# A change to a kernel

A Trainium2 kernel in raw Bass. Each change is traced through the code before it is run; then its result is given, and at the end why.

## The inputs

The reference program's inputs, by name, type and shape:

~~~text
x: float32 [1024, 512]
src: int32 [16384]
dst: int32 [16384]
L0_gnn_W: float32 [512, 512]
L0_gnn_b: float32 [512]
L0_gnn_diffusion_weights: float32 [4]
L0_ffn_router_w: float32 [64, 512]
L0_ffn_bias: float32 [64]
L0_ffn_shared_w_gate: float32 [2, 256, 512]
L0_ffn_shared_w_up: float32 [2, 256, 512]
L0_ffn_shared_w_down: float32 [2, 512, 256]
L0_ffn_w_gate: float32 [64, 256, 512]
L0_ffn_w_up: float32 [64, 256, 512]
L0_ffn_w_down: float32 [64, 512, 256]
L1_gnn_wc: float32 [512, 512]
L1_gnn_wn: float32 [512, 512]
L1_gnn_bias: float32 [512]
L1_ffn_gate_w: float32 [8, 512]
L1_ffn_w1: float32 [8, 256, 512]
L1_ffn_w2: float32 [8, 512, 256]
L1_ffn_w3: float32 [8, 256, 512]
L1_ffn_sw1: float32 [256, 512]
L1_ffn_sw2: float32 [512, 256]
~~~

## The kernel

This version passes the check below. Parts that the changes do not touch are left out, as marked.

~~~python
from contextlib import ExitStack
import concourse.bass as bass
from concourse import mybir
ALU = mybir.AluOpType
ACT = mybir.ActivationFunctionType
F32 = mybir.dt.float32
F32R = mybir.dt.float32r
F16 = mybir.dt.float16
BF16 = mybir.dt.bfloat16
I32 = mybir.dt.int32
U32 = mybir.dt.uint32
X = mybir.AxisListType.X
P = 128
N = 1024
D = 512
NT = N // P
KD = D // P
NE = 16384
EC = NE // P
GROUP = 64
OHB = 16
HEAD = 5
RING = 8
STEPS = 3
OHS = NT + EC
E0 = 64
TOP = 6
CAP = N * TOP * 2 // E0
CB = CAP - P
SLOTS = E0 * CAP
F = 256
KF = F // P
GU = 2 * KD * F
WROW = GU + KF * D
SH = 2
E1 = 8
T1 = N // P + E1 - 1
EPS = 1e-5
FAR = float(1 << 20)
def build(nc, x, pairs, w0, b0, dw, rwT, rbias, sgT, suT, sdT, we0, wc, wn, b1, gwT, we1, sw1T, sw2T, out):
    xn_dram = nc.dram_tensor("xn_dram", [N, D], F32, kind="Internal").ap()
    slot_token = nc.dram_tensor("slot_token", [SLOTS, 1], F32, kind="Internal").ap()
    slot_out = nc.dram_tensor("slot_out", [SLOTS, D], F32, kind="Internal").ap()
    sorted_in = nc.dram_tensor("sorted_in", [T1 * P, D], F32, kind="Internal").ap()
    block_tot = nc.dram_tensor("block_tot", [NT, P], F32, kind="Internal").ap()
    moved = nc.dram_tensor("moved", [NE, 2], I32, kind="Internal").ap()
    sorted_out = nc.dram_tensor("sorted_out", [T1 * P, D], F32, kind="Internal").ap()
    with ExitStack() as ctx:
        def sb(name, shape, dt=F32):
            return ctx.enter_context(nc.sbuf_tensor(name, shape, dt))
        def sem(name):
            return ctx.enter_context(nc.semaphore(name))
        ps = ctx.enter_context(nc.psum_tensor("ps", [P, 8, 512], F32))
        xres = sb("xres", [P, NT, D])
        xn = sb("xn", [P, NT, D])
        with nc.sbuf_tensor("xnT", [P, KD, N], F32) as xnT:
            pass
        cur1_lo = sb("cur1_lo", [P, NT, D], F32R)
        with nc.sbuf_tensor("zone", [P, 20480], F32) as zone:
            pass
        S = sb("S", [P, NT, N], F32R)
        cur0_hi = sb("cur0_hi", [P, NT, D], F32R)
        cur0_lo = sb("cur0_lo", [P, NT, D], F32R)
        cur1_hi = sb("cur1_hi", [P, NT, D], F32R)
        cur = ((cur0_hi, cur0_lo), (cur1_hi, cur1_lo))
        mT = sb("mT", [P, NT, N], F32R)
        identr = sb("identr", [P, P], F32R)
        onesr = sb("onesr", [P, 2], F32R)
        ring = sb("ring", [P, 2, WROW])
        ident = sb("ident", [P, P])
        tri = sb("tri", [P, P], BF16)
        ones = sb("ones", [P, P], BF16)
        iota = sb("iota", [P, N], F16)
        segs = sb("segs", [P, NT * E0], BF16)
        segs8 = sb("segs8", [P, NT * E1], BF16)
# ... lines 76 to 80 left out
        b1b = sb("b1b", [P, D])
# ... lines 82 to 87 left out
        rstd = sb("rstd", [P, NT])
# ... lines 89 to 106 left out
        t1e = sb("t1e", [1, 16], I32)
# ... lines 108 to 121 left out
        small = zone[:, 17664:17920]
# ... lines 123 to 148 left out
        def table(j):
            return zone[:, 15360 + 512 * j:15872 + 512 * j]
        def by_e(t):
            return t.rearrange("p (i e) -> p i e", e=E0)
# ... lines 153 to 158 left out
        wcs = su
        s1w = zone[:, 4096:5120].rearrange("p (k n) -> p k n", k=KD)
        s2w = zone[:, 5120:6144].rearrange("p (k n) -> p k n", k=KF)
        gact = zone[:, 0:2048].rearrange("p (f n) -> p f n", f=KF)
        viol_ready, edges_final, lo_ready, lo_done, cols_done, cols_ready = [
            sem(n) for n in ("viol_ready", "edges_final", "lo_ready", "lo_done", "cols_done", "cols_ready")]
        vrow_ready, vsum_done, pairf_ready, words_ready, cnt_ready = [
            sem(n) for n in ("vrow_ready", "vsum_done", "pairf_ready", "words_ready", "cnt_ready")]
        g_dma, g_step, g_go = sem("g_dma"), sem("g_step"), sem("g_go")
        ld_x, ld_edge, ld_w0, ld_bc, ld_small = [sem(f"ld_{n}") for n in ("x", "edge", "w0", "bc", "small")]
        ld_shared, ld_c, ld_s1 = [sem(f"ld_{n}") for n in ("shared", "c", "s1")]
        const_ready = sem("const_ready")
        pool_step = sem("pool_step")
        zero_ready, zeroed = sem("zero_ready"), sem("zeroed")
        dve_step, edgef_ready = sem("dve_step"), sem("edgef_ready")
        xn_ready, tr_done, tr_evac = sem("xn_ready"), sem("tr_done"), sem("tr_evac")
        var_ready, std_ready = sem("var_ready"), sem("std_ready")
        vart_ready, stdt_ready = sem("vart_ready"), sem("stdt_ready")
        h_done, h_evac, h_hi, h_lo, h_term = [sem(n) for n in ("h_done", "h_evac", "h_hi", "h_lo", "h_term")]
# ... lines 178 to 189 left out
        xg_ready = [sem(f"xg_ready{u}") for u in range(2)]
        wgu_ready = [sem(f"wgu_ready{u}") for u in range(2)]
        wd_ready = [sem(f"wd_ready{u}") for u in range(2)]
        xt_done, xt_evac = sem("xt_done"), sem("xt_evac")
        gu_done, sil_ready, act_ready = sem("gu_done"), sem("sil_ready"), sem("act_ready")
        dn_done, oa_ready, obb_ready = sem("dn_done"), sem("oa_ready"), sem("obb_ready")
        o_stored = [sem(f"o_stored{u}") for u in range(2)]
        gat_ready = [sem(f"gat_ready{u}") for u in range(4)]
        gat_used = sem("gat_used")
        be_hi = sem("be_hi")
        be_done, be_evac, al_done, al_evac, ga_done, ga_evac = [sem(n) for n in ("be_done", "be_evac", "al_done", "al_evac", "ga_done", "ga_evac")]
        lg1_done, sel1_ready, rank1_done, t1_ready, d1i_ready = [sem(n) for n in ("lg1_done", "sel1_ready", "rank1_done", "t1_ready", "d1i_ready")]
        s1_done, s1_act, s2_done, s2_evac = [sem(n) for n in ("s1_done", "s1_act", "s2_done", "s2_evac")]
        scattered1, x1_ready = sem("scattered1"), [sem(f"x1_ready{u}") for u in range(2)]
        y1_stored = [sem(f"y1_stored{u}") for u in range(2)]
        out_ready, out_done = sem("out_ready"), sem("out_done")
        rows = lambda t: t.rearrange("(i p) d -> p i d", p=P)
        xn_rows = rows(xn_dram)
        def flags(eng, j):
            return eng.value_load(fullw[0:1, bass.ds(j, 1)], min_val=0, max_val=2 ** (RING + 2) - 1)
        H_BANKS = (2, 3, 4, 7)
        def bit(word, i):
            return (word // 2 ** i) % 2
        def by_size(eng, full, work):
            if full is None:
                work(P)
                return
            with eng.If(full > 0):
                work(CAP)
            with eng.Else():
                work(P)
        block = ctx.enter_context(nc.Block())
        @block.sync
        def _(sp):
            sp.dma_start(xres[:], rows(x)).then_inc(ld_x, 16)
            sp.dma_start(pair_i[:], pairs.rearrange("(c j) t -> c j t", j=P)).then_inc(ld_edge, 16)
            sp.dma_start(next_i[0:P - 1, :], pairs.rearrange("(c j) t -> c j t", j=P)[1:P, 0, :]).then_inc(ld_edge, 16)
            sp.dma_start(w0s, w0.rearrange("(k p) n -> p k n", p=P)).then_inc(ld_w0, 16)
            sp.dma_start(rw[:], rwT.rearrange("(k p) n -> p k n", p=P)).then_inc(ld_small, 16)
            sp.dma_start(gw[:], gwT.rearrange("(k p) n -> p k n", p=P)).then_inc(ld_small, 16)
            sp.dma_start(b0b[:], b0.partition_broadcast(P)).then_inc(ld_bc, 16)
            sp.dma_start(b1b[:], b1.partition_broadcast(P)).then_inc(ld_bc, 16)
            sp.dma_start(dwb[:], dw.partition_broadcast(P)).then_inc(ld_bc, 16)
            sp.dma_start(rb[:], rbias.partition_broadcast(P)).then_inc(ld_bc, 16)
            sp.wait_ge(zero_ready, 1)
            sp.dma_start(slot_token.rearrange("(p c) o -> p (c o)", p=P), zeros[:, 0:SLOTS // P]).then_inc(zeroed, 16)
# ... lines 236 to 239 left out
            for u in range(2):
                sp.dma_start(ring[:, u, 0:GU], we0[u, :, 0:GU]).then_inc(wgu_ready[u], 16)
                sp.dma_start(ring[:, u, GU:WROW], we0[u, :, GU:WROW]).then_inc(wd_ready[u], 16)
            sp.wait_ge(s_done, STEPS * NT)
            sp.wait_ge(s_evac, STEPS * NT)
# ... lines 245 to 253 left out
            with sp.Fori(0, E0 // 2 - 1) as g:
                e = g * 2
                for u in range(2):
                    nxt = we0[bass.ds(e + u + 2, 1)].rearrange("o p n -> p (o n)")
                    sp.wait_ge(gu_done, e + u + 1)
                    sp.dma_start(ring[:, u, 0:GU], nxt[:, 0:GU]).then_inc(wgu_ready[u], 16)
                    sp.wait_ge(dn_done, e + u + 1)
                    sp.dma_start(ring[:, u, GU:WROW], nxt[:, GU:WROW]).then_inc(wd_ready[u], 16)
            sp.wait_ge(sh_done, 2 * 4)
            sp.dma_start(wns, wn.rearrange("(k p) n -> p k n", p=P)).then_inc(ld_c, 16)
            sp.dma_start(wcs, wc.rearrange("(k p) n -> p k n", p=P)).then_inc(ld_c, 16)
            sp.wait_ge(shd_done, NT)
            sp.dma_start(s1w, sw1T.rearrange("(k p) n -> p k n", p=P)).then_inc(ld_s1, 16)
            sp.dma_start(s2w, sw2T.rearrange("(k p) n -> p k n", p=P)).then_inc(ld_s1, 16)
            sp.wait_ge(dn_done, E0)
            sp.wait_ge(t1_ready, 1)
            sp.wait_ge(scattered1, 16 * NT)
            for t in range(T1):
                u, e = t % 2, E0 + t
                ex = sp.value_load(t1e[0:1, t:t + 1], min_val=0, max_val=E1 - 1)
                own = we1[bass.ds(ex, 1)].rearrange("o p n -> p (o n)")
                if t >= 2:
                    sp.wait_ge(xt_done, e - 1)
                sp.dma_start(xg[:, u, 0:D], sorted_in[t * P:(t + 1) * P, :]).then_inc(x1_ready[u], 16)
                if t >= 2:
                    sp.wait_ge(gu_done, e - 1)
                sp.dma_start(ring[:, u, 0:GU], own[:, 0:GU]).then_inc(wgu_ready[u], 16)
                if t >= 2:
                    sp.wait_ge(dn_done, e - 1)
                sp.dma_start(ring[:, u, GU:WROW], own[:, GU:WROW]).then_inc(wd_ready[u], 16)
            for i in range(NT):
                sp.wait_ge(out_ready, i + 1)
                sp.dma_start(out[i * P:(i + 1) * P, :], xres[:, i, :]).then_inc(out_done, 16)
            sp.wait_ge(out_done, 16 * NT)
        @block.gpsimd
        def _(pool):
            steps = [0]
            def link(ins):
                steps[0] += 1
                ins.then_inc(pool_step, 1)
                pool.wait_ge(pool_step, steps[0])
# ... lines 295 to 306 left out
            pool.memset(segs[:].rearrange("p (i e) -> p i e", e=E0)[:, :, 0:1], 0.0)
            pool.memset(segs8[:].rearrange("p (i e) -> p i e", e=E1)[:, :, 0:1], 0.0).then_inc(const_ready, 1)
            pool.wait_ge(viol_ready, 1)
            bad = pool.value_load(viol[0:1, 0:1], min_val=0, max_val=NE)
            with pool.If(bad > 0):
                gs = [0]
                gd = [0]
                def done(ins):
                    gs[0] += 1
                    ins.then_inc(g_step, 1)
                    pool.wait_ge(g_step, gs[0])
                def landed(ins):
                    gd[0] += 16
                    ins.then_inc(g_dma, 16)
                    pool.wait_ge(g_dma, gd[0])
# ... lines 322 to 347 left out
                with pool.Fori(0, P) as j:
                    pool.tensor_copy(g_col, g_posi[:, bass.ds(j, 1)]).then_inc(g_step, 1)
                    pool.tensor_copy(g_pair, pair_i[:, bass.ds(j, 1), :].rearrange("p o t -> p (o t)")).then_inc(g_step, 1)
                    pool.wait_ge(g_step, j * 2 + (gs[0] + 2))
                    pool.sem_inc(g_go, 1)
                    pool.indirect_dma_start(moved, bass.IndirectOffsetOnAxis(g_col, 0), g_pair, None).then_inc(g_dma, 16)
                    pool.wait_ge(g_dma, j * 16 + (gd[0] + 16))
                    pool.sem_inc(g_go, 1)
# ... lines 356 to 359 left out
            for g in range(EC // RING):
# ... lines 361 to 363 left out
                pool.tensor_scalar(ohd[:, c, :], ohd[:, c, :], 0.0, None, ALU.is_equal).then_inc(ohd_ready, 1)
            pool.wait_ge(zeroed, 16 * (T1 + 2))
            for k in range(TOP):
                pool.wait_ge(dki_ready, k + 1)
                for i in range(NT):
                    pool.indirect_dma_start(slot_token, bass.IndirectOffsetOnAxis(dki[:, k, i:i + 1], 0), tokf[:, i:i + 1], None,
                                            bounds_check=SLOTS - 1, oob_is_err=False).then_inc(scattered, 16)
            pool.wait_ge(xn_stored, 16)
            pool.wait_ge(idx_ready, 1)
            def gather(u, e, full):
                pool.tensor_copy(colA[:, u:u + 1], idxA[:, bass.ds(e, 1)]).then_inc(col_ready, 1)
                pool.tensor_copy(colB[:, u:u + 1], idxB[:, bass.ds(e, 1)]).then_inc(col_ready, 1)
                pool.wait_ge(col_ready, (e + 1) * 2)
                pool.sem_inc(gather_go, 1)
                pool.indirect_dma_start(xg[:, u, 0:D], None, xn_dram, bass.IndirectOffsetOnAxis(colA[:, u:u + 1], 0)).then_inc(xg_ready[u], 16)
                def second(n):
                    if n > P:
                        pool.indirect_dma_start(xg[0:CB, u, D:2 * D], None, xn_dram,
                                                bass.IndirectOffsetOnAxis(colB[:, u:u + 1], 0)).then_inc(xg_ready[u], 16)
                    else:
                        pool.dma_start(xg[0:1, u, D:D + 16], xn_dram[0:1, 0:16]).then_inc(xg_ready[u], 16)
                by_size(pool, full, second)
            pool.wait_ge(full_ready, 1)
            word = flags(pool, 0)
            for i in range(RING):
                if i >= 2:
                    pool.wait_ge(xt_done, i - 1)
                gather(i % 2, i, bit(word, i))
            with pool.Fori(1, E0 // RING) as g:
                word = flags(pool, g)
                for i in range(RING):
                    pool.wait_ge(xt_done, g * RING + (i - 1))
                    gather(i % 2, g * RING + i, bit(word, i))
            for u in range(2):
                pool.wait_ge(o_stored[u], 32 * (E0 // 2))
            for j in range(NT * TOP):
                i, k = j // TOP, j % TOP
                if j >= 4:
                    pool.wait_ge(gat_used, j - 3)
                pool.indirect_dma_start(gat[:, j % 4, :], None, slot_out, bass.IndirectOffsetOnAxis(gki[:, k, i:i + 1], 0),
                                        bounds_check=SLOTS - 1, oob_is_err=False).then_inc(gat_ready[j % 4], 16)
            pool.wait_ge(d1i_ready, 1)
            for i in range(NT):
                pool.indirect_dma_start(sorted_in, bass.IndirectOffsetOnAxis(d1i[:, i:i + 1], 0), xn[:, i, :], None,
                                        bounds_check=T1 * P - 1, oob_is_err=False).then_inc(scattered1, 16)
            for u in range(2):
                pool.wait_ge(y1_stored[u], 16 * ((T1 + 1 - u) // 2))
            for i in range(NT):
                j = NT * TOP + i
                pool.wait_ge(gat_used, j - 3)
                pool.indirect_dma_start(gat[:, j % 4, :], None, sorted_out, bass.IndirectOffsetOnAxis(d1i[:, i:i + 1], 0),
                                        bounds_check=T1 * P - 1, oob_is_err=False).then_inc(gat_ready[j % 4], 16)
        @block.scalar
        def _(sc):
            def copy(o, i):
                return nc.scalar.activation(o, i, ACT.Copy)
            def evac_transposes(ln):
                if ln == 0:
                    sc.wait_ge(var_ready, 1)
                    nc.scalar.activation(rstd[:], rstd[:], ACT.Sqrt).then_inc(std_ready, 1)
                for i in range(NT):
                    if ln:
                        sc.wait_ge(vart_ready, NT * (ln - 1) + i + 1)
                        nc.scalar.activation(rstd[:, i:i + 1], rstd[:, i:i + 1], ACT.Sqrt).then_inc(stdt_ready, 1)
                    sc.wait_ge(tr_done, NT * ln + i + 1)
                    copy(xnT[:, :, i * P:(i + 1) * P], ps[:, i % 2, :].rearrange("p (k n) -> p k n", k=KD)).then_inc(tr_evac, 1)
            evac_transposes(0)
            sc.wait_ge(ld_bc, 64)
            for i in range(NT + 1):
                if i < NT:
# ... lines 434 to 448 left out
            def shared_evac(j):
                f, h = j % 4, j // 4
                sc.wait_ge(sh_done, j + 1)
                g = 4 + 2 * (j % 2)
                nc.scalar.activation(sact[:, f, h * 512:(h + 1) * 512], ps[:, g, :], ACT.Silu).then_inc(sh_sil, 1)
            sc.wait_ge(lgc_ready, 1)
            nc.scalar.activation(tmp, tmp, ACT.Exp).then_inc(ex_ready, 1)
            for j in range(8):
                shared_evac(j)
            def expert(u, e, full):
                def products(n):
                    sc.wait_ge(gu_done, e + 1)
                    nc.scalar.activation(sil[:, u, :].rearrange("p (f n) -> p f n", f=KF)[:, :, 0:n],
                                         ps[:, 2 * u, 0:KF * CAP].rearrange("p (f n) -> p f n", f=KF)[:, :, 0:n], ACT.Silu).then_inc(sil_ready, 1)
                by_size(sc, full, products)
            def expert_out(u, e, stored, full):
# ... lines 465 to 470 left out
                def second(n):
                    if n > P:
                        sc.wait_ge(obb_ready, e + 1)
                        nc.scalar.dma_start(slot_out[bass.ds(e * CAP + P, CB), :], ob[0:CB, u, D:2 * D]).then_inc(o_stored[u], 16)
                    else:
                        sc.sem_inc(o_stored[u], 16)
# ... lines 477 to 480 left out
            def step(i, e, stored, word, last=0):
                u = i % 2
                if last < 2:
                    expert(1 - u, e + 1, bit(word, i + 1))
                expert_out(u, e, stored, bit(word, i))
# ... lines 486 to 495 left out
            for i in range(NT):
                sc.wait_ge(vart_ready, NT + i + 1)
                nc.scalar.activation(rstd[:, i:i + 1], rstd[:, i:i + 1], ACT.Sqrt).then_inc(stdt_ready, 1)
                sc.wait_ge(tr_done, NT * 2 + i + 1)
                copy(xnT[:, :, i * P:(i + 1) * P], ps[:, i % 2, :].rearrange("p (k n) -> p k n", k=KD)).then_inc(tr_evac, 1)
                sc.wait_ge(be_done, i + 1)
                copy(beta_hi[:, i, :], ps[:, 2 + i % 2, :]).then_inc(be_hi, 1)
            evac_transposes(3)
            for j in range(4):
# ... lines 505 to 508 left out
            for t in range(T1):
                u, e = t % 2, E0 + t
                if t < T1 - 1:
                    expert(1 - u, e + 1, None)
                sc.wait_ge(dn_done, e + 1)
                if t >= 2:
                    sc.wait_ge(y1_stored[u], 16 * (t // 2))
                copy(ob[:, u, 0:D], ps[:, 6, :]).then_inc(oa_ready, 1)
                sc.wait_ge(oa_ready, e + 1)
                nc.scalar.dma_start(sorted_out[t * P:(t + 1) * P, :], ob[:, u, 0:D]).then_inc(y1_stored[u], 16)
        @block.vector
        def _(ve):
            v = nc.vector
            steps = [0, 0]
            def link(ins):
                steps[0] += 1
                ins.then_inc(dve_step, 1)
                ve.wait_ge(dve_step, steps[0])
            def layernorm(ln):
                for i in range(NT):
                    last = v.bn_stats(stats[:, i, :], xres[:, i, :])
                link(last)
                for i in range(NT):
                    last = v.bn_aggr(mv[:, i, :], stats[:, i, :])
                link(last)
                v.tensor_scalar(rstd[:], mv[:, :, 1], EPS, None, ALU.add).then_inc(var_ready, 1)
                ve.wait_ge(std_ready, ln + 1)
                link(v.reciprocal(rstd[:], rstd[:]))
                for i in range(NT):
                    v.tensor_scalar(xn[:, i, :], xres[:, i, :], mv[:, i, 0:1], rstd[:, i:i + 1],
                                    ALU.subtract, ALU.mult).then_inc(xn_ready, 1)
            def layernorm_tile(i):
                link(v.bn_stats(stats[:, i, :], xres[:, i, :]))
                link(v.bn_aggr(mv[:, i, :], stats[:, i, :]))
                steps[1] += 1
                v.tensor_scalar(rstd[:, i:i + 1], mv[:, i, 1:2], EPS, None, ALU.add).then_inc(vart_ready, 1)
                ve.wait_ge(stdt_ready, steps[1])
                link(v.reciprocal(rstd[:, i:i + 1], rstd[:, i:i + 1]))
                v.tensor_scalar(xn[:, i, :], xres[:, i, :], mv[:, i, 0:1], rstd[:, i:i + 1],
                                ALU.subtract, ALU.mult).then_inc(xn_ready, 1)
            def edges_to_float():
                v.tensor_copy(pair_f, pair_i[:].rearrange("c j t -> c t j"))
                link(v.tensor_scalar(blk_i, pair_i[:, :, 1], 7, None, ALU.logical_shift_right))
                link(v.tensor_copy(blk, blk_i))
            ve.wait_ge(ld_edge, 32)
            edges_to_float()
            nxt, n1, n2 = small[:, 0:1], small[:, 1:2], small[:, 2:3]
            link(v.memset(nxt, float(N)))
            link(v.tensor_copy(nxt[0:P - 1], next_i[0:P - 1, 1:2]))
            v.tensor_tensor(n1, pair_f[:, 1, P - 1:P], nxt, ALU.is_gt)
            link(v.tensor_tensor(pick[:, 0:P - 1], blk[:, 0:P - 1], blk[:, 1:P], ALU.is_gt))
            link(v.tensor_reduce(n2, pick[:, 0:P - 1], X, ALU.add))
            link(v.memset(onesf, 1.0))
            v.tensor_tensor(small[:, 3:4], n1, n2, ALU.add).then_inc(vrow_ready, 1)
            ve.wait_ge(vsum_done, 1)
            v.tensor_copy(viol[:], ps[0:1, 7, 0:1]).then_inc(viol_ready, 1)
            ve.wait_ge(ld_x, 16)
            layernorm(0)
            ve.wait_ge(const_ready, 1)
            ve.wait_ge(edges_final, 1)
            edges_to_float()
            v.tensor_scalar(diag, ident[:], blk[:, 0:1], None, ALU.mult)
            for b in range(1, NT):
                link(v.tensor_scalar(pick, blk, float(b), None, ALU.is_lt))
                link(v.tensor_reduce(small[:, 8 + b:9 + b], pick, X, ALU.add))
            v.memset(zerob, 0.0).then_inc(pairf_ready, 1)
            ve.wait_ge(cols_done, 1)
# ... lines 576 to 584 left out
            link(v.tensor_reduce(small[:, 32:48], pk, X, ALU.add))
            v.tensor_copy(words[:], small[0:1, 32:48]).then_inc(words_ready, 1)
            def evacuate_h(i):
                ve.wait_ge(h_done, i + 1)
                v.tensor_tensor(xn[:, i, :], ps[:, H_BANKS[i % 4], :], b0b[:], ALU.add).then_inc(h_evac, 1)
                if i >= 1:
                    split_h(i - 1)
            def split_h(i):
                ve.wait_ge(h_hi, i + 1)
                v.tensor_tensor(cur0_lo[:, i, :], xn[:, i, :], cur0_hi[:, i, :].bitcast(F32), ALU.subtract).then_inc(h_lo, 1)
            v.tensor_copy(identr[:], ident[:])
            v.tensor_copy(onesr[:], onesf[:, 0:2])
            ve.wait_ge(ld_bc, 64)
            for i in range(4):
                evacuate_h(i)
# ... lines 600 to 616 left out
            def onehot_src(u, h, s_):
                v.tensor_scalar(ohs[:, u, :], iota[:, h * 512:(h + 1) * 512], s_, None, ALU.is_equal).then_inc(oh_ready, 1)
# ... lines 619 to 656 left out
            def bc(t):
                return t.unsqueeze(2).broadcast_to([P, NT, E0])
            def seg_sum(o, t):
                return v.tensor_reduce(o, by_e(t), X, ALU.add)
# ... lines 661 to 688 left out
            def shared_mul(j):
                ve.wait_ge(sh_sil, j + 1)
                blk = sact[:, j % 4, j // 4 * 512:(j // 4 + 1) * 512]
                v.tensor_tensor(blk, blk, ps[:, 5 + 2 * (j % 2), :], ALU.mult).then_inc(sh_act, 1)
# ... lines 693 to 723 left out
            for i in range(NT):
                ve.wait_ge(shd_done, i + 1)
                v.scalar_tensor_tensor(xres[:, i, :], ps[:, 4 + i % 4, :], 1.0 / SH, xres[:, i, :], ALU.mult, ALU.add).then_inc(shd_evac, 1)
                if i == NT // 2 - 1:
                    ve.wait_ge(tki_tr, 1)
                    v.tensor_copy(idxA[:], ps[:, 2, 0:E0])
                    v.tensor_copy(idxB[:], ps[0:CB, 2, E0:2 * E0]).then_inc(idx_ready, 1)
            def xt_evacuate(u, e, full):
                def rows_of(n):
                    ve.wait_ge(xt_done, e + 1)
                    v.tensor_copy(xT[:, u, :].rearrange("p (b k n) -> p b k n", b=2, k=2)[:, :, :, 0:n],
                                  ps[:, 4:6, 0:2 * CAP].rearrange("p b (k n) -> p b k n", k=2)[:, :, :, 0:n]).then_inc(xt_evac, 1)
                by_size(ve, full, rows_of)
            def multiply(u, e, full):
                def products(n):
                    ve.wait_ge(sil_ready, e + 1)
                    v.tensor_tensor(act[:, u, :, 0:n], sil[:, u, :].rearrange("p (f n) -> p f n", f=KF)[:, :, 0:n],
                                    ps[:, 2 * u + 1, 0:KF * CAP].rearrange("p (f n) -> p f n", f=KF)[:, :, 0:n], ALU.mult).then_inc(act_ready, 1)
                by_size(ve, full, products)
            def second_out(u, e, stored, full):
                def rows_of(n):
                    if n > P:
                        ve.wait_ge(dn_done, e + 1)
                        if stored is not None:
                            ve.wait_ge(o_stored[u], stored)
                        v.tensor_copy(ob[0:CB, u, D:2 * D], ps[0:CB, 7, :]).then_inc(obb_ready, 1)
                    else:
                        ve.sem_inc(obb_ready, 1)
                by_size(ve, full, rows_of)
# ... lines 753 to 756 left out
            def step(i, e, stored, word, last=0):
                u = i % 2
                if last < 2:
                    multiply(1 - u, e + 1, bit(word, i + 1))
                if last < 1:
                    xt_evacuate(u, e + 2, bit(word, i + 2))
                second_out(u, e, stored, bit(word, i))
# ... lines 764 to 769 left out
            word = flags(ve, E0 // RING - 1)
            for i in range(RING):
                e = E0 - RING + i
                step(i, e, 32 * (e // 2), word, last=max(0, i - RING + 3))
            ve.wait_ge(cnt_ready, 1)
            v.reciprocal(cnt[:], cnt[:])
            def add_alpha(i):
                ve.wait_ge(al_done, i + 1)
                v.tensor_tensor(xres[:, i, :], xres[:, i, :], ps[:, 4 + i % 2, :], ALU.add).then_inc(al_evac, 1)
                ve.wait_ge(al_evac, i + 1)
                link(v.tensor_tensor(xres[:, i, :], xres[:, i, :], b1b[:], ALU.add))
            def split_beta(i):
                ve.wait_ge(be_hi, i + 1)
                v.tensor_tensor(beta_lo[:, i, :], ps[:, 2 + i % 2, :], beta_hi[:, i, :].bitcast(F32), ALU.subtract).then_inc(be_evac, 1)
            for i in range(NT):
                for k in range(TOP):
                    j = i * TOP + k
                    ve.wait_ge(gat_ready[j % 4], 16 * (j // 4 + 1))
                    if k >= 1:
                        ve.wait_ge(gat_used, j)
                    v.scalar_tensor_tensor(xres[:, i, :], gat[:, j % 4, :], gk[:, k, i:i + 1], xres[:, i, :], ALU.mult, ALU.add).then_inc(gat_used, 1)
                ve.wait_ge(gat_used, (i + 1) * TOP)
                layernorm_tile(i)
                if i >= 1:
                    split_beta(i - 1)
                    add_alpha(i - 1)
            split_beta(NT - 1)
            add_alpha(NT - 1)
            for i in range(NT):
                ve.wait_ge(ga_done, i + 1)
                v.scalar_tensor_tensor(xres[:, i, :], ps[:, 6 + i % 2, :], cnt[:, i:i + 1], xres[:, i, :], ALU.mult, ALU.add).then_inc(ga_evac, 1)
                ve.wait_ge(ga_evac, i + 1)
                layernorm_tile(i)
            W8 = NT * E1
            def t8(t):
                return t[:, 0:W8].rearrange("p (i e) -> p i e", e=E1)
            def bc8(t):
                return t.unsqueeze(2).broadcast_to([P, NT, E1])
            lg, one, cum, place = utmp[:, 0, 0:64], utmp[:, 0, 64:128], utmp[:, 0, 128:192], utmp[:, 0, 192:256]
            oneb = utmp[:, 0, 256:288].bitcast(BF16)
# ... lines 810 to 834 left out
            link(v.tensor_scalar(r1, r1, float(E1 - 1), None, ALU.min))
            v.tensor_copy(t1e[:], r1[0:1, :]).then_inc(t1_ready, 1)
            for i in range(NT):
                ve.wait_ge(s2_done, i + 1)
                v.tensor_tensor(xres[:, i, :], xres[:, i, :], ps[:, 6 + i % 2, :], ALU.add).then_inc(s2_evac, 1)
            xt_evacuate(0, E0, None)
            xt_evacuate(1, E0 + 1, None)
# ... lines 842 to 848 left out
            for i in range(NT):
                j = NT * TOP + i
                ve.wait_ge(gat_ready[j % 4], 16 * (j // 4 + 1))
                v.tensor_tensor(xres[:, i, :], xres[:, i, :], gat[:, j % 4, :], ALU.add).then_inc(out_ready, 1)
                ve.wait_ge(out_ready, i + 1)
                v.tensor_copy(red[:, 5, 0:1], red[:, 0, 0:1]).then_inc(gat_used, 1)
        @block.tensor
        def _(pe):
            t_ = nc.tensor
            def mm(o, l, r, start, stop):
                return t_.matmul(o, l, r, start=start, stop=stop)
            def tokens(k, i):
                return xnT[:, k, i * P:(i + 1) * P]
            def transpose_rows(ln, i):
                pe.wait_ge(xn_ready, NT * ln + i + 1)
                if i >= 2:
                    pe.wait_ge(tr_evac, NT * ln + i - 1)
                for k in range(KD):
                    last = t_.transpose(ps[:, i % 2, k * P:(k + 1) * P], xn[:, i, k * P:(k + 1) * P], ident[:])
                last.then_inc(tr_done, 1)
# ... lines 869 to 889 left out
            def outer(dst, src, out_, first):
                return t_.matmul(out_, dst, src, start=first, stop=False, skip_group_check=True).then_inc(oh_used, 1)
# ... lines 892 to 918 left out
                def add(o, l, r, start, stop):
                    return t_.matmul(o, l, r, start=start, stop=stop, skip_group_check=True)
# ... lines 921 to 926 left out
            def router(i):
                pe.wait_ge(s_evac, (STEPS - 1) * NT + 3)
                pe.wait_ge(tr_evac, NT + i + 1)
                for k in range(KD):
                    last = mm(ps[:, 2, i * E0:(i + 1) * E0], tokens(k, i), rw[:, k, :], k == 0, k == KD - 1)
                return last
# ... lines 933 to 952 left out
            def shared(j):
                f, h = j % 4, j // 4
                if j >= 2:
                    pe.wait_ge(sh_act, j - 1)
                for w, g in ((sg, 4 + 2 * (j % 2)), (su, 5 + 2 * (j % 2))):
                    for k in range(KD):
                        last = mm(ps[:, g, :], w[:, k, f * P:(f + 1) * P], xnT[:, k, h * 512:(h + 1) * 512], k == 0, k == KD - 1)
                last.then_inc(sh_done, 1)
# ... lines 961 to 992 left out
            pe.wait_ge(idx_ready, 1)
            def turn(u, e, n, first, full):
                pe.wait_ge((x1_ready if full is None else xg_ready)[u], n)
                if not first:
                    pe.wait_ge(xt_evac, e)
                def rows_of(n):
                    for k in range(KD):
                        o = (k % 2) * CAP
                        last = t_.transpose(ps[:, 4 + k // 2, o:o + P], xg[:, u, k * P:(k + 1) * P], ident[:])
                        if n > P:
                            last = t_.transpose(ps[:, 4 + k // 2, o + P:o + CAP], xg[0:CB, u, D + k * P:D + (k + 1) * P], ident[0:CB, 0:CB])
                    last.then_inc(xt_done, 1)
                by_size(pe, full, rows_of)
            def gate_up(u, e, n, full):
                pe.wait_ge(wgu_ready[u], n)
                pe.wait_ge(xt_evac, e + 1)
                def products(n):
                    for g in range(2):
                        for f in range(KF):
                            for k in range(KD):
                                last = mm(ps[:, 2 * u + g, f * CAP:f * CAP + n],
                                          ring[:, u, (g * KD + k) * F + f * P:(g * KD + k) * F + (f + 1) * P],
                                          xT[:, u, k * CAP:k * CAP + n], k == 0, k == KD - 1)
                    last.then_inc(gu_done, 1)
                by_size(pe, full, products)
            def down(u, e, n, first, full):
                pe.wait_ge(act_ready, e + 1)
                pe.wait_ge(wd_ready[u], n)
                if not first:
                    pe.wait_ge(oa_ready, e)
                    if full is not None:
                        pe.wait_ge(obb_ready, e)
                def products(n):
                    for o, lo, hi in ((6, 0, P), (7, P, CAP)):
                        if lo < n:
                            for f in range(KF):
                                last = mm(ps[0:hi - lo, o, :], act[:, u, f, lo:hi],
                                          ring[:, u, GU + f * D:GU + (f + 1) * D], f == 0, f == KF - 1)
                    last.then_inc(dn_done, 1)
                by_size(pe, full, products)
            pe.wait_ge(full_ready, 1)
            word = flags(pe, 0)
            turn(0, 0, 32, True, bit(word, 0))
            turn(1, 1, 32, False, bit(word, 1))
            gate_up(0, 0, 16, bit(word, 0))
            def step(i, e, gu_n, turn_n, down_n, word, first=False, last=0):
                u = i % 2
                if last < 2:
                    gate_up(1 - u, e + 1, gu_n, bit(word, i + 1))
                if last < 1:
                    turn(u, e + 2, turn_n, False, bit(word, i + 2))
                down(u, e, down_n, first, bit(word, i))
# ... lines 1045 to 1057 left out
            for i in range(NT):
# ... lines 1059 to 1065 left out
                if i >= 2:
                    pe.wait_ge(al_evac, i - 1)
                for k in range(KD):
                    last = mm(ps[:, 4 + i % 2, :], tokens(k, i), wcs[:, k, :], k == 0, k == KD - 1)
                last.then_inc(al_done, 1)
            pe.wait_ge(be_evac, NT)
            for i in range(NT):
                if i >= 2:
                    pe.wait_ge(ga_evac, i - 1)
                for b in range(NT):
                    for part, beta in enumerate((beta_hi, beta_lo)):
                        last = mm(ps[:, 6 + i % 2, :], mT[:, b, i * P:(i + 1) * P], beta[:, b, :], b + part == 0, b + part == NT)
                last.then_inc(ga_done, 1)
                if i >= 1:
                    transpose_rows(3, i - 1)
# ... lines 1081 to 1086 left out
            pe.wait_ge(ld_s1, 32)
            pe.wait_ge(al_evac, NT)
            for j in range(4):
                f, h = j % 2, j // 2
# ... lines 1091 to 1104 left out
            pe.wait_ge(s1_act, 4)
            pe.wait_ge(ga_evac, NT)
            for i in range(NT):
                if i >= 2:
                    pe.wait_ge(s2_evac, i - 1)
                for f in range(KF):
                    last = mm(ps[:, 6 + i % 2, :], gact[:, f, i * P:(i + 1) * P], s2w[:, f, :], f == 0, f == KF - 1)
                last.then_inc(s2_done, 1)
            pe.wait_ge(s2_evac, NT)
            uses = E0 // 2
            turn(0, E0, 16, False, None)
            turn(1, E0 + 1, 16, False, None)
            gate_up(0, E0, 16 * (uses + 1), None)
            for t in range(T1):
                u, e = t % 2, E0 + t
                if t < T1 - 1:
                    gate_up(1 - u, e + 1, 16 * (uses + (t + 1) // 2 + 1), None)
                if t < T1 - 2:
                    turn(u, e + 2, 16 * (t // 2 + 2), False, None)
                down(u, e, 16 * (uses + t // 2 + 1), False, None)
def kernel(**inputs):
    import numpy as np
    import concourse.bacc as bacc
    from concourse.bass_utils import run_bass_kernel_spmd
    a = {k: np.asarray(v) for k, v in inputs.items()}
    def chunked(w):
        e, k, m = w.shape
        return w.reshape(e, k // P, P, m).transpose(0, 2, 1, 3).reshape(e, P, -1)
    def turned(w):
        return w.transpose(0, 2, 1)
    arrays = {
        "x": a["x"],
        "pairs": np.stack([a["src"], a["dst"]], axis=1),
        "w0": a["L0_gnn_W"], "b0": a["L0_gnn_b"], "dw": a["L0_gnn_diffusion_weights"],
        "rwT": a["L0_ffn_router_w"].T, "rbias": a["L0_ffn_bias"],
        "sgT": a["L0_ffn_shared_w_gate"].reshape(SH * F, D).T,
        "suT": a["L0_ffn_shared_w_up"].reshape(SH * F, D).T,
        "sdT": turned(a["L0_ffn_shared_w_down"]).reshape(SH * F, D),
        "we0": np.concatenate([chunked(turned(a["L0_ffn_w_gate"])), chunked(turned(a["L0_ffn_w_up"])),
                               chunked(turned(a["L0_ffn_w_down"]))], axis=2),
        "wc": a["L1_gnn_wc"], "wn": a["L1_gnn_wn"], "b1": a["L1_gnn_bias"],
        "gwT": a["L1_ffn_gate_w"].T,
        "we1": np.concatenate([chunked(turned(a["L1_ffn_w1"])), chunked(turned(a["L1_ffn_w3"])),
                               chunked(turned(a["L1_ffn_w2"]))], axis=2),
        "sw1T": a["L1_ffn_sw1"].T, "sw2T": a["L1_ffn_sw2"].T,
    }
    arrays = {f"in_{k}": np.ascontiguousarray(v) for k, v in arrays.items()}
    nc = bacc.Bacc("TRN2", target_bir_lowering=False, num_devices=1)
    args = [nc.dram_tensor(k, v.shape, mybir.dt.from_np(v.dtype), kind="ExternalInput").ap() for k, v in arrays.items()]
    args.append(nc.dram_tensor("out", (N, D), F32, kind="ExternalOutput").ap())
    build(nc, *args)
    r = run_bass_kernel_spmd(nc, [arrays], core_ids=[0])
    return r.results[0]["out"]
~~~

## The check

Each version is built for the chip and then run in the instruction-level simulator with its race detector on. The run must end, and the outputs must be finite and agree with the reference within bounds. A version can fail by a data race, a semaphore race, a deadlock, NaN or inf, wrong values, a read of memory that it has not written, or a refusal by the build. The simulator fills memory that was never written with NaN and refuses most reads of bytes that still belong to an earlier tile. The race detector takes semaphore waits and drains, with what follows from them, as order. Queue order serves between TensorE's matmuls and transposes, except in the row-tile case below; on another engine it does not order a compute instruction's write after an earlier compute instruction's read, whatever the distance. It also counts as data races, when nothing orders them, two engines on one PSUM bank and 32-partition quadrant, reads included; two matmuls from different row tiles of one tiling mode into one bank and quadrant; and two Pool instructions in which different Q7 cores both read or both write the same 16 partitions, the cores being counted from each operand's start partition. A wait on an engine's compute instruction covers its earlier compute instructions. Most reads of SBUF or PSUM bytes last written under another tensor's name are refused, padding included.

## Change 1, to the kernel above

~~~diff
--- before.py
+++ after.py
@@ -63,6 +63,8 @@
         cur0_lo = sb("cur0_lo", [P, NT, D], F32R)
         cur1_hi = sb("cur1_hi", [P, NT, D], F32R)
         cur = ((cur0_hi, cur0_lo), (cur1_hi, cur1_lo))
+        with nc.sbuf_tensor("spare", [P, 2, WROW], F32) as spare:
+            pass
         mT = sb("mT", [P, NT, N], F32R)
         identr = sb("identr", [P, P], F32R)
         onesr = sb("onesr", [P, 2], F32R)
@@ -196,11 +198,12 @@
         o_stored = [sem(f"o_stored{u}") for u in range(2)]
         gat_ready = [sem(f"gat_ready{u}") for u in range(4)]
         gat_used = sem("gat_used")
-        be_hi = sem("be_hi")
+        be_hi, bias_added = sem("be_hi"), sem("bias_added")
         be_done, be_evac, al_done, al_evac, ga_done, ga_evac = [sem(n) for n in ("be_done", "be_evac", "al_done", "al_evac", "ga_done", "ga_evac")]
         lg1_done, sel1_ready, rank1_done, t1_ready, d1i_ready = [sem(n) for n in ("lg1_done", "sel1_ready", "rank1_done", "t1_ready", "d1i_ready")]
         s1_done, s1_act, s2_done, s2_evac = [sem(n) for n in ("s1_done", "s1_act", "s2_done", "s2_evac")]
         scattered1, x1_ready = sem("scattered1"), [sem(f"x1_ready{u}") for u in range(2)]
+        w1_ready = [sem(f"w1_ready{u}") for u in range(4)]
         y1_stored = [sem(f"y1_stored{u}") for u in range(2)]
         out_ready, out_done = sem("out_ready"), sem("out_done")
         rows = lambda t: t.rearrange("(i p) d -> p i d", p=P)
@@ -208,6 +211,8 @@
         def flags(eng, j):
             return eng.value_load(fullw[0:1, bass.ds(j, 1)], min_val=0, max_val=2 ** (RING + 2) - 1)
         H_BANKS = (2, 3, 4, 7)
+        def tile_buffer(t):
+            return (ring, spare)[t % 4 // 2][:, t % 2, :]
         def bit(word, i):
             return (word // 2 ** i) % 2
         def by_size(eng, full, work):
@@ -221,7 +226,8 @@
         block = ctx.enter_context(nc.Block())
         @block.sync
         def _(sp):
-            sp.dma_start(xres[:], rows(x)).then_inc(ld_x, 16)
+            for h in range(2):
+                sp.dma_start(xres[:, h * 4:(h + 1) * 4, :], rows(x)[:, h * 4:(h + 1) * 4, :]).then_inc(ld_x, 16)
             sp.dma_start(pair_i[:], pairs.rearrange("(c j) t -> c j t", j=P)).then_inc(ld_edge, 16)
             sp.dma_start(next_i[0:P - 1, :], pairs.rearrange("(c j) t -> c j t", j=P)[1:P, 0, :]).then_inc(ld_edge, 16)
             sp.dma_start(w0s, w0.rearrange("(k p) n -> p k n", p=P)).then_inc(ld_w0, 16)
@@ -265,22 +271,24 @@
             sp.wait_ge(shd_done, NT)
             sp.dma_start(s1w, sw1T.rearrange("(k p) n -> p k n", p=P)).then_inc(ld_s1, 16)
             sp.dma_start(s2w, sw2T.rearrange("(k p) n -> p k n", p=P)).then_inc(ld_s1, 16)
+            def tile_weights(t):
+                ex = sp.value_load(t1e[0:1, t:t + 1], min_val=0, max_val=E1 - 1)
+                if t >= 4:
+                    sp.wait_ge(dn_done, E0 + t - 3)
+                sp.dma_start(tile_buffer(t), we1[bass.ds(ex, 1)].rearrange("o p n -> p (o n)")).then_inc(w1_ready[t % 4], 16)
             sp.wait_ge(dn_done, E0)
+            sp.wait_ge(ga_done, NT)
             sp.wait_ge(t1_ready, 1)
+            tile_weights(0)
+            tile_weights(1)
             sp.wait_ge(scattered1, 16 * NT)
             for t in range(T1):
-                u, e = t % 2, E0 + t
-                ex = sp.value_load(t1e[0:1, t:t + 1], min_val=0, max_val=E1 - 1)
-                own = we1[bass.ds(ex, 1)].rearrange("o p n -> p (o n)")
+                u = t % 2
                 if t >= 2:
-                    sp.wait_ge(xt_done, e - 1)
+                    sp.wait_ge(xt_done, E0 + t - 1)
                 sp.dma_start(xg[:, u, 0:D], sorted_in[t * P:(t + 1) * P, :]).then_inc(x1_ready[u], 16)
-                if t >= 2:
-                    sp.wait_ge(gu_done, e - 1)
-                sp.dma_start(ring[:, u, 0:GU], own[:, 0:GU]).then_inc(wgu_ready[u], 16)
-                if t >= 2:
-                    sp.wait_ge(dn_done, e - 1)
-                sp.dma_start(ring[:, u, GU:WROW], own[:, GU:WROW]).then_inc(wd_ready[u], 16)
+                if t < T1 - 2:
+                    tile_weights(t + 2)
             for i in range(NT):
                 sp.wait_ge(out_ready, i + 1)
                 sp.dma_start(out[i * P:(i + 1) * P, :], xres[:, i, :]).then_inc(out_done, 16)
@@ -396,12 +404,19 @@
                     gather(i % 2, g * RING + i, bit(word, i))
             for u in range(2):
                 pool.wait_ge(o_stored[u], 32 * (E0 // 2))
+            def add_bias(i):
+                pool.wait_ge(al_evac, i + 1)
+                pool.tensor_tensor(xres[:, i, :], xres[:, i, :], b1b[:], ALU.add).then_inc(bias_added, 1)
             for j in range(NT * TOP):
                 i, k = j // TOP, j % TOP
+                if k == 3 and i >= 2:
+                    add_bias(i - 2)
                 if j >= 4:
                     pool.wait_ge(gat_used, j - 3)
                 pool.indirect_dma_start(gat[:, j % 4, :], None, slot_out, bass.IndirectOffsetOnAxis(gki[:, k, i:i + 1], 0),
                                         bounds_check=SLOTS - 1, oob_is_err=False).then_inc(gat_ready[j % 4], 16)
+            for i in range(NT - 2, NT):
+                add_bias(i)
             pool.wait_ge(d1i_ready, 1)
             for i in range(NT):
                 pool.indirect_dma_start(sorted_in, bass.IndirectOffsetOnAxis(d1i[:, i:i + 1], 0), xn[:, i, :], None,
@@ -524,17 +539,17 @@
                 steps[0] += 1
                 ins.then_inc(dve_step, 1)
                 ve.wait_ge(dve_step, steps[0])
-            def layernorm(ln):
+            def layernorm_stats():
                 for i in range(NT):
+                    ve.wait_ge(ld_x, 16 * (1 + i // 4))
                     last = v.bn_stats(stats[:, i, :], xres[:, i, :])
                 link(last)
                 for i in range(NT):
                     last = v.bn_aggr(mv[:, i, :], stats[:, i, :])
                 link(last)
                 v.tensor_scalar(rstd[:], mv[:, :, 1], EPS, None, ALU.add).then_inc(var_ready, 1)
-                ve.wait_ge(std_ready, ln + 1)
-                link(v.reciprocal(rstd[:], rstd[:]))
-                for i in range(NT):
+            def normalise(tiles):
+                for i in tiles:
                     v.tensor_scalar(xn[:, i, :], xres[:, i, :], mv[:, i, 0:1], rstd[:, i:i + 1],
                                     ALU.subtract, ALU.mult).then_inc(xn_ready, 1)
             def layernorm_tile(i):
@@ -550,6 +565,7 @@
                 v.tensor_copy(pair_f, pair_i[:].rearrange("c j t -> c t j"))
                 link(v.tensor_scalar(blk_i, pair_i[:, :, 1], 7, None, ALU.logical_shift_right))
                 link(v.tensor_copy(blk, blk_i))
+            layernorm_stats()
             ve.wait_ge(ld_edge, 32)
             edges_to_float()
             nxt, n1, n2 = small[:, 0:1], small[:, 1:2], small[:, 2:3]
@@ -560,10 +576,12 @@
             link(v.tensor_reduce(n2, pick[:, 0:P - 1], X, ALU.add))
             link(v.memset(onesf, 1.0))
             v.tensor_tensor(small[:, 3:4], n1, n2, ALU.add).then_inc(vrow_ready, 1)
+            ve.wait_ge(std_ready, 1)
+            link(v.reciprocal(rstd[:], rstd[:]))
+            normalise(range(4))
             ve.wait_ge(vsum_done, 1)
             v.tensor_copy(viol[:], ps[0:1, 7, 0:1]).then_inc(viol_ready, 1)
-            ve.wait_ge(ld_x, 16)
-            layernorm(0)
+            normalise(range(4, NT))
             ve.wait_ge(const_ready, 1)
             ve.wait_ge(edges_final, 1)
             edges_to_float()
@@ -776,8 +794,6 @@
             def add_alpha(i):
                 ve.wait_ge(al_done, i + 1)
                 v.tensor_tensor(xres[:, i, :], xres[:, i, :], ps[:, 4 + i % 2, :], ALU.add).then_inc(al_evac, 1)
-                ve.wait_ge(al_evac, i + 1)
-                link(v.tensor_tensor(xres[:, i, :], xres[:, i, :], b1b[:], ALU.add))
             def split_beta(i):
                 ve.wait_ge(be_hi, i + 1)
                 v.tensor_tensor(beta_lo[:, i, :], ps[:, 2 + i % 2, :], beta_hi[:, i, :].bitcast(F32), ALU.subtract).then_inc(be_evac, 1)
@@ -797,6 +813,7 @@
             add_alpha(NT - 1)
             for i in range(NT):
                 ve.wait_ge(ga_done, i + 1)
+                ve.wait_ge(bias_added, i + 1)
                 v.scalar_tensor_tensor(xres[:, i, :], ps[:, 6 + i % 2, :], cnt[:, i:i + 1], xres[:, i, :], ALU.mult, ALU.add).then_inc(ga_evac, 1)
                 ve.wait_ge(ga_evac, i + 1)
                 layernorm_tile(i)
@@ -1003,21 +1020,23 @@
                             last = t_.transpose(ps[:, 4 + k // 2, o + P:o + CAP], xg[0:CB, u, D + k * P:D + (k + 1) * P], ident[0:CB, 0:CB])
                     last.then_inc(xt_done, 1)
                 by_size(pe, full, rows_of)
-            def gate_up(u, e, n, full):
-                pe.wait_ge(wgu_ready[u], n)
+            def gate_up(u, e, n, full, tile=0):
+                w = ring[:, u, :] if full is not None else tile_buffer(tile)
+                pe.wait_ge(wgu_ready[u] if full is not None else w1_ready[tile % 4], n)
                 pe.wait_ge(xt_evac, e + 1)
                 def products(n):
                     for g in range(2):
                         for f in range(KF):
                             for k in range(KD):
                                 last = mm(ps[:, 2 * u + g, f * CAP:f * CAP + n],
-                                          ring[:, u, (g * KD + k) * F + f * P:(g * KD + k) * F + (f + 1) * P],
+                                          w[:, (g * KD + k) * F + f * P:(g * KD + k) * F + (f + 1) * P],
                                           xT[:, u, k * CAP:k * CAP + n], k == 0, k == KD - 1)
                     last.then_inc(gu_done, 1)
                 by_size(pe, full, products)
-            def down(u, e, n, first, full):
+            def down(u, e, n, first, full, tile=0):
+                w = ring[:, u, :] if full is not None else tile_buffer(tile)
                 pe.wait_ge(act_ready, e + 1)
-                pe.wait_ge(wd_ready[u], n)
+                pe.wait_ge(wd_ready[u] if full is not None else w1_ready[tile % 4], n)
                 if not first:
                     pe.wait_ge(oa_ready, e)
                     if full is not None:
@@ -1027,7 +1046,7 @@
                         if lo < n:
                             for f in range(KF):
                                 last = mm(ps[0:hi - lo, o, :], act[:, u, f, lo:hi],
-                                          ring[:, u, GU + f * D:GU + (f + 1) * D], f == 0, f == KF - 1)
+                                          w[:, GU + f * D:GU + (f + 1) * D], f == 0, f == KF - 1)
                     last.then_inc(dn_done, 1)
                 by_size(pe, full, products)
             pe.wait_ge(full_ready, 1)
@@ -1111,17 +1130,16 @@
                     last = mm(ps[:, 6 + i % 2, :], gact[:, f, i * P:(i + 1) * P], s2w[:, f, :], f == 0, f == KF - 1)
                 last.then_inc(s2_done, 1)
             pe.wait_ge(s2_evac, NT)
-            uses = E0 // 2
             turn(0, E0, 16, False, None)
             turn(1, E0 + 1, 16, False, None)
-            gate_up(0, E0, 16 * (uses + 1), None)
+            gate_up(0, E0, 16, None, tile=0)
             for t in range(T1):
                 u, e = t % 2, E0 + t
                 if t < T1 - 1:
-                    gate_up(1 - u, e + 1, 16 * (uses + (t + 1) // 2 + 1), None)
+                    gate_up(1 - u, e + 1, 16 * ((t + 1) // 4 + 1), None, tile=t + 1)
                 if t < T1 - 2:
                     turn(u, e + 2, 16 * (t // 2 + 2), False, None)
-                down(u, e, 16 * (uses + t // 2 + 1), False, None)
+                down(u, e, 16 * (t // 4 + 1), False, None, tile=t)
 def kernel(**inputs):
     import numpy as np
     import concourse.bacc as bacc
~~~

### Trace

1. The hunks, in order.
- `spare` [P, 2, WROW] F32 is opened and closed before `mT`, so it lies over what is allocated next.
- New semaphores `bias_added` and `w1_ready[0..3]`; helper `tile_buffer(t)`.
- The `x` load becomes two DMAs into `xres` tiles 0-3 and 4-7, both on `ld_x`.
- SP: `tile_weights` loads whole rows for layer 1, after an added `ga_done` wait; tiles 0 and 1 are loaded before the `scattered1` wait.
- Pool: `add_bias(i)` on `xres`; the matching DVE add and two waits go away; a `bias_added` wait precedes the `ga` add.
- DVE: `layernorm` is split into `layernorm_stats` (per-tile `ld_x` waits, before the edge work) and `normalise`.
- PE: `gate_up` and `down` take weights from `tile_buffer(tile)` and counts from `w1_ready`.

2. Where does `spare` lie? WROW = 2·4·256 + 2·512 = 3072 floats, so `spare` takes 2·3072·4 = 24576 bytes. `mT` is 8·1024·4 = 32768 bytes and is allocated from the same start, so it covers `spare` wholly. `zone` is 81920 bytes, which is S 32768 plus three buffers of 16384; it ends where `spare` begins. No space is added. The printed readers of `mT` are the `ga` matmuls, and SP runs `sp.wait_ge(ga_done, NT)` before any tile load. The bytes are later read under the name `spare`, which the DMA wrote. Any views in the left-out lines cannot be judged. On the printed lines this closes.

3. Are the weight buffers reused safely? Tiles 0 and 1 go to `ring`, 2 and 3 to `spare`, 4 to `ring` again. Tiles 0 and 1 follow `sp.wait_ge(dn_done, E0)`, so all 64 layer-0 experts have finished with `ring`. For t = 4 the wait is `dn_done >= 65`, which is tile 0's `down`. For t = 14 it is `dn_done >= 75`, and tile 10 is the 75th. Counts: tile 0 waits for 16 on `w1_ready[0]`, tile 4 for 32, tile 7 for 32 on index 3, and tile 14 for 16·(14//4+1) = 64 on index 2, which tiles 2, 6, 10 and 14 raise. A DMA on one index is issued only after its predecessor was consumed, so only one is in flight per semaphore. The counts are sound.

4. Can SP and PE block each other? SP at t = 2 waits for `xt_done >= 65` (turn of tile 0), loads x2, then waits for `dn_done >= 65` for weights 4. PE's first trip is gate_up(1), turn(2), down(0), and turn(2) needs only x2, issued before that wait. On the middle trip t = 6, turn(8) needs x8; SP must first pass weights 9, which need `dn_done >= 70`, tile 5's `down`, already issued on the previous PE trip. On the last trips, SP at t = 12 loads weights 14 after tile 10's `down`, while PE needs them in gate_up(14) at trip 13. Trips 13 and 14 load only x. No cycle appears.

5. Is the early load ahead of `scattered1` harmful? The `we1` rows depend only on `t1e`, and `sp.wait_ge(t1_ready, 1)` precedes `value_load`. The `sorted_in` reads still come after `sp.wait_ge(scattered1, 16 * NT)`. This order holds.

6. Is `add_bias` legal and ordered? Both inputs and the output are SBUF, so Pool may use them. It waits for `al_evac >= i + 1`, and that increment sits on the DVE add that writes the same `xres` tile; earlier DVE reads in the layernorm are covered by it. DVE passed `ld_bc >= 64` long before, which orders the load of `b1b`. The next user waits `ve.wait_ge(bias_added, i + 1)`. The removed `al_evac` wait and `link` on DVE guarded only that tile's second add.

7. Could the Pool wait stall the gathers? At i = 2, k = 3, Pool has issued j = 0..14 and waits for `al_evac >= 1`. DVE reaches add_alpha(0) after layernorm_tile(1), which needs gathers j = 0..11, all issued. At i = 7 it waits for `al_evac >= 6`, that is add_alpha(5), after layernorm_tile(6), needing j up to 41, while Pool has passed j = 44. Biases 6 and 7 follow the last gather. It progresses.

8. Does the moved first layernorm lose an order? `var_ready` rises once, ACT takes the square root in place and raises `std_ready`; `ve.wait_ge(std_ready, 1)` precedes the linked reciprocal. The edge work between them names `small`, `pick` and `blk`, not `rstd`. `normalise(range(4))` waits on nothing from PE, and `xn_ready` still reaches 8. No deadlock arises.

9. What does the first `ld_x` wait prove? SP issues, with no wait between them,
`sp.dma_start(xres[:, h * 4:(h + 1) * 4, :], ...).then_inc(ld_x, 16)` for h = 0 and 1. DVE then runs `ve.wait_ge(ld_x, 16 * (1 + i // 4))`: the threshold is 16 for i = 0..3 and 32 for i = 4..7. Each DMA spans 128 partitions, so up to sixteen engines each add 1 as their own share lands. The value 16 can be made of, say, 12 increments of the first DMA and 4 of the second. The Trainium skill's page "DMA: Bandwidth & Descriptors" states exactly this: with two DMAs in flight on one semaphore, a wait for the first multiple can pass before the first has fully landed.

10. Does anything earlier close that? Both DMAs are SP's first instructions, and the DVE statistics are now the first DVE work, ahead of `ve.wait_ge(ld_edge, 32)`. Being on one SP queue gives no completion order either; the same page says completion is not FIFO per issuing engine. The later threshold 32 is the full total and is sound, but `bn_stats` on tiles 0-3 has already been let through by 16. By contrast `ld_edge`, with two DMAs, is waited at its total of 32. The suspicion stands: different increments can meet the wait for 16.

11. Weighing. The buffer overlay, the `w1_ready` counts and the Pool bias add all close on printed waits. The `ld_x` wait for 16 is ambiguous in the program's structure, whatever the timing, and is met at DVE's very first instruction. The unordered read of `xres` is its consequence; the defect itself is in the semaphore. The forecast is a report of a semaphore race on `ld_x`.

Verdict before the run: it fails with a semaphore race (chance of passing: 5 in 100).

### Result

The version failed with a semaphore race.

~~~text
SemaphoreRace: DVE (I-2678) waits for semaphore $114 ld_x >= 16, which can be met by SP (I-52) (incremented it to 16) and also by SP (I-53) (incremented it to 32): on hardware the wait may pass after either.
~~~

## Trying a fix

Steps 9 and 10 found it: I-52 and I-53 are the two `xres` loads raising `ld_x`, to 16 and 32 in the message's account, and I-2678 is a statistics wait at 16. The second load needs its own semaphore, preserving the split.

~~~diff
--- before.py
+++ after.py
@@ -170,5 +170,5 @@
         ld_x, ld_edge, ld_w0, ld_bc, ld_small = [sem(f"ld_{n}") for n in ("x", "edge", "w0", "bc", "small")]
         ld_shared, ld_c, ld_s1 = [sem(f"ld_{n}") for n in ("shared", "c", "s1")]
-        const_ready = sem("const_ready")
+        const_ready, ld_xhi = sem("const_ready"), sem("ld_xhi")
         pool_step = sem("pool_step")
         zero_ready, zeroed = sem("zero_ready"), sem("zeroed")
@@ -228,5 +228,5 @@
         def _(sp):
             for h in range(2):
-                sp.dma_start(xres[:, h * 4:(h + 1) * 4, :], rows(x)[:, h * 4:(h + 1) * 4, :]).then_inc(ld_x, 16)
+                sp.dma_start(xres[:, h * 4:(h + 1) * 4, :], rows(x)[:, h * 4:(h + 1) * 4, :]).then_inc((ld_x, ld_xhi)[h], 16)
             sp.dma_start(pair_i[:], pairs.rearrange("(c j) t -> c j t", j=P)).then_inc(ld_edge, 16)
             sp.dma_start(next_i[0:P - 1, :], pairs.rearrange("(c j) t -> c j t", j=P)[1:P, 0, :]).then_inc(ld_edge, 16)
@@ -542,5 +542,5 @@
             def layernorm_stats():
                 for i in range(NT):
-                    ve.wait_ge(ld_x, 16 * (1 + i // 4))
+                    ve.wait_ge((ld_x, ld_xhi)[i // 4], 16)
                     last = v.bn_stats(stats[:, i, :], xres[:, i, :])
                 link(last)
~~~

Each semaphore now receives one DMA's 16 increments, so each wait for 16 proves its own four tiles. One semaphore is added and no space. A hidden risk remains: `viol` is now read from bank 7 after the first four `xn_ready` increments, and `H_BANKS` gives that bank to h tile 3. The left-out PE lines likely transpose a later tile first, which would order it. A pass is likely. Chance of passing: 82 in 100.

The patched version passed the check.

The run confirms that one semaphore per half removes the race. It does not show how the patched version behaves on a chip, where it was not run. The patch cures the fault: each 16 now has one source, and the split load and the early statistics stay, so nothing is given up. The forecast's remark on the order of the bank 7 accesses guessed at left-out PE lines. The run reported nothing there, and the printed waits on `ld_edge`, `ld_bc` and `ld_s1` ask for full totals.

## Why change 1 failed

With loads like these two on one semaphore, an increment that a wait did not count is safe only when it is ordered after the wait, or after the increments that the wait counted. The second load's increments were ordered after neither. The check's message names both loads as able to meet the wait, and the Trainium skill's page "DMA: Bandwidth & Descriptors" describes this case of two DMAs in flight on one semaphore.

In the original kernel one DMA loaded all of `xres`, so its 16 was a total.

A chip would be exposed too: `bn_stats` could read rows not yet landed.

The trace in hindsight. Step 9 decided it, and step 10 rightly found no earlier wait that closes it. Recounted, these hold: `spare` 24576 bytes, `mT` 32768, `dn_done >= 75` for tile 14, `w1_ready[2]` at 64, and `al_evac >= 6` with Pool past j = 44.

Step 2 left possible views in unprinted lines open, and step 8 relied on names whose definitions are partly unprinted. Step 8 also left out that the read of `ps[0:1, 7, 0:1]` into `viol` now follows the first four `xn_ready` increments. What orders it before the later use of bank 7 is not in the printed lines.

The patched version keeps the overlay, the buffer counts, Pool's `add_bias` and the split layernorm, so the check accepts them together; that settles nothing about the chip. The trace named no second fault, and the run showed none.

To carry over. When one DMA is split into several so that a consumer can start on the first part, check that no wait uses a partial total of a semaphore shared by loads in flight together. For such loads, wait for the full total or give each part its own semaphore. A partial total is sound where the later load is issued only after that wait, or after a wait for the earlier load's full count.
